# Spectral convolution, normalisation and nearest-codebook lookup added to the input

A Trainium2 kernel in raw Bass, and a series of changes to it. Each change is traced through the code, then its result is given.

A first phase takes cosine transforms of the 256 channel groups and their statistics, a second mixes the kept modes with the weights, and `body_b` then handles the groups in a software pipeline of 16 steps `k` per group. In `body_b` the tensor engine scores codebook pairs and inverts the transform of later groups, the scalar engine evacuates and normalises, the vector engine finds the best pair, and gpsimd gathers table rows into `q` and adds the chosen half to `X`. Of the 16 dot products that choose the half, `sum_products` on the vector engine sums columns 0 to 7 and `sum_product` on the scalar engine sums columns 8 to 15. Every engine runs its own unrolled or `Fori` program. Order between engines comes only from counted semaphores, waited through `need` or a direct `wait_ge`.

## The inputs

The reference program's inputs, by name, type and shape:

~~~text
x: float32 [8, 64, 256, 256]
L0_conv_weights1: float32 [64, 64, 32, 32]
L0_conv_weights2: float32 [64, 64, 32, 32]
L1_conv_embeddings: float32 [64, 1024]
~~~

## The kernel

This version passes the check below.

~~~python
from contextlib import ExitStack
import numpy as np
import concourse.bass as bass
from concourse import mybir
ALU = mybir.AluOpType
ACT = mybir.ActivationFunctionType
AX_X = mybir.AxisListType.X
F32 = mybir.dt.float32
F16 = mybir.dt.float16
I32 = mybir.dt.int32
U32 = mybir.dt.uint32
RMAX = bass.bass_isa.ReduceOp.max
P = 128
B, C, H, W = 8, 64, 256, 256
CG = 2
NG = B * C // CG
U = 8
NI = NG // U
T2 = H // P
MX, MY = 64, 32
HALF = MX // 2 * MY
CH = 128
NCH = HALF // CH
KX = CH // MY
CB = 512 // C
NB = MY // CB
WI = 16
WO = C // WI
D = 64
K = 1024
NP = K // 2
NT = CG * H * W // D // P
ROW = 3 * D + 4
TA = 8
DC = float((2 * (H - 1)) * (2 * (W - 1)))
EPS = 1e-5
E_SCALE = 2.0 ** 14
Y_SCALE = 2.0 ** 7
ONE = 2.0 ** 15
class Group:
    def __init__(self, i, r):
        self.i, self.r = i, r
        self.n = U * i + r
        self.buf8, self.buf4, self.buf2 = r % 8, r % 4, r % 2
    def visit(self, size):
        return U // size * self.i + self.r // size
    def exists(self):
        return not isinstance(self.n, int) or 0 <= self.n < NG
class Pair:
    def __init__(self, i, r):
        self.i, self.r = i, r
        self.n = U // 2 * i + r
        self.buf4, self.buf2 = r % 4, r % 2
    def visit(self, size):
        return U // 2 // size * self.i + self.r // size
    def exists(self):
        return not isinstance(self.n, int) or 0 <= self.n < NG // 2
    def group(self, half):
        return Group(self.i, 2 * self.r + half)
def need(eng, sem, count):
    if not isinstance(count, int) or count > 0:
        eng.wait_ge(sem, count)
def program(nc, x, w1, w2, emb, c_fh, c_fw, c_ih, c_iw, c_id, c_gm, c_rm, out):
    spec = nc.dram_tensor("spec", [B, C, MX * MY], F32, kind="Internal").ap()
    mixed = nc.dram_tensor("mixed", [NG, MX, CG * MY], F32, kind="Internal").ap()
    table = nc.dram_tensor("table", [NP, ROW], F32, kind="Internal").ap()
    x_g = x.rearrange("b (g i) (p t) w -> (b g) p i (t w)", i=CG, t=T2)
    out_g = out.rearrange("b (g i) (p t) w -> (b g) p i (t w)", i=CG, t=T2)
    spec_g = spec.rearrange("b (g i) (x y) -> (b g) x i y", i=CG, y=MY)
    spec_c = spec.rearrange("b c m -> c b m")
    mixed_b = mixed.rearrange("(b g) x f -> b g x f", b=B)
    w_m = [w.rearrange("i o x y -> i o (x y)") for w in (w1, w2)]
    with ExitStack() as ctx:
        def sb(name, shape, dt=F32):
            return ctx.enter_context(nc.sbuf_tensor(name, shape, dt))
        def sem(name):
            return ctx.enter_context(nc.semaphore(name))
        bank = [ctx.enter_context(nc.psum_tensor(f"bank{n}", [P, 512], F32)) for n in range(6)]
        conv = ctx.enter_context(nc.psum_tensor("conv", [P, T2, 512], F32))
        bank += [conv[:, t] for t in range(T2)]
        fh = sb("fh", [P, T2, MX])
        fw = sb("fw", [P, 2, MY])
        ih = sb("ih", [MX, T2 * P])
        iw = sb("iw", [CG * MY, CG * W])
        ident = sb("ident", [P, P])
        gmask = sb("gmask", [P, C // CG])
        rmask = sb("rmask", [P, 3])
        avg = sb("avg", [P, P])
        ones = sb("ones", [D, P])
        mhalf = sb("mhalf", [P, B])
        avg_all = sb("avg_all", [P, P])
        consts = ((fh, c_fh), (fw, c_fw), (ih, c_ih), (iw, c_iw), (ident, c_id), (gmask, c_gm), (rmask, c_rm))
        E = sb("E", [P, NP, 2])
        S = sb("S", [P, 2, NP])
        S2 = sb("S2", [P, 2, NP])
        eh = sb("eh", [P, 2, NP], F16)
        el = sb("el", [P, 2, NP], F16)
        part = sb("part", [P, 2, NP], F16)
        tb = sb("tb", [P, 4, ROW])
        tsq = sb("tsq", [P, 4, 2, D])
        tnorm = sb("tnorm", [P, 4, 2])
        sc = sb("sc", [P, 9])
        amax0, amax, inv_a, inv_s, ymul, ymulh, bscale, escale, ymuln = (sc[:, n:n + 1] for n in range(9))
        X = sb("X", [P, 8, CG * T2 * W])
        st = sb("st", [P, U, 2, 6])
        mvs = sb("mvs", [P, U, 2])
        mv_all = sb("mv_all", [P, NG, 2])
        dev_all = sb("dev_all", [P, NG])
        mean_all = sb("mean_all", [P, NG])
        sel8 = sb("sel8", [P, B, C // CG])
        v_c = sb("v_c", [P, B])
        r_c = sb("r_c", [P, B])
        m_c = sb("m_c", [P, B])
        dc_fix = sb("dc_fix", [C, B])
        Us = sb("Us", [2 * MX, 2, 512])
        UTs = sb("UTs", [P, 2, 512])
        Fs = sb("Fs", [2 * MX, 4, CG * MY])
        arena = sb("arena", [P, 2 * C * CH])
        Wc = arena[:].rearrange("p (v o m) -> p v o m", v=2, o=C)
        taken = [0]
        def from_arena(*dims):
            size = int(np.prod(dims))
            taken[0] += size
            assert taken[0] <= 2 * C * CH
            names = "abc"[:len(dims)]
            return arena[:, taken[0] - size:taken[0]].rearrange(
                f"p ({' '.join(names)}) -> p {' '.join(names)}", **dict(zip(names, dims)))
        Xc = sb("Xc", [P, 2, B, CH])
        Xb = sb("Xb", [P, 2, CH, 2 * B])
        Oc = sb("Oc", [P, 2, C, MY])
        M = sb("M", [MX, 2, CG * MY])
        Ts = sb("Ts", [CG * MY, T2 * P])
        sums = sb("sums", [P, 2])
        squares = sb("squares", [P, CG * T2 * W], F16)
        small = sb("small", [P, 8])
        delta2, ve, rs, rr, rrn, nb = (small[:, n:n + 1] for n in range(6))
        mean1 = sb("mean1", [P, 2])
        YS = sb("YS", [P, NT, 2 * D], F16)
        Y = from_arena(4, NT, D)
        t1 = sb("t1", [P, 2, NT, P], F16)
        t2 = sb("t2", [P, 2, NT, P], F16)
        R = from_arena(4, NP)
        Fm = from_arena(4, NP)
        mx = sb("mx", [P, 4])
        idx = sb("idx", [P, 2, NT, 8], U32)
        q = from_arena(2, NT, ROW)
        prod = from_arena(NT, D)
        dot = sb("dot", [P, NT])
        odd = sb("odd", [P, NT], I32)
        consts_in = sem("consts_in")
        emb_in = sem("emb_in")
        held = {n: sem(f"held_{n}") for n in ("pe", "act", "dve", "pool", "sp")}
        dve_step = sem("dve_step")
        ids_ready = sem("ids_ready")
        amax_in = sem("amax_in")
        amax_all = sem("amax_all")
        esq_in = sem("esq_in")
        esq_done = sem("esq_done")
        tab_tr = sem("tab_tr")
        tab_ready = sem("tab_ready")
        tab_out = sem("tab_out")
        codes_ready = sem("codes_ready")
        xa_in = [sem(f"xa_in{n}") for n in range(U)]
        a_h, a_u, a_tr, a_ut, a_w, a_f = (sem(n) for n in ("a_h", "a_u", "a_tr", "a_ut", "a_w", "a_f"))
        a_bn, a_mv, a_mvc = (sem(n) for n in ("a_bn", "a_mv", "a_mvc"))
        fs_out = [sem(f"fs_out{n}") for n in range(4)]
        s_mean, s_dev, s_var, s_ve, s_rstd = (sem(n) for n in ("s_mean", "s_dev", "s_var", "s_ve", "s_rstd"))
        w_in = [sem(f"w_in{n}") for n in range(2)]
        xs_in = [sem(f"xs_in{n}") for n in range(2)]
        m_x, m_mm, m_ev = (sem(n) for n in ("m_x", "m_mm", "m_ev"))
        o_out = [sem(f"o_out{n}") for n in range(2)]
        x_in = [sem(f"x_in{n}") for n in range(8)]
        m_in = [sem(f"m_in{n}") for n in range(2)]
        y_out = [sem(f"y_out{n}") for n in range(8)]
        gath = [sem(f"gath{n}") for n in range(4)]
        b_inv, b_t, b_conv, b_x1, b_sq, b_st, b_delta2, b_ve, b_rs, b_rr, b_nb = (
            sem("b_" + n) for n in "inv t conv x1 sq st delta2 ve rs rr nb".split())
        b_y, b_yl, b_sc, b_rl, b_ttr, b_mi, b_p, b_red, b_dot, b_sel, b_pr, b_fin = (
            sem("b_" + n) for n in "y yl sc rl ttr mi p red dot sel pr fin".split())
        turned = [sem(f"turned{n}") for n in range(2)]
        t2_in = [sem(f"t2_in{n}") for n in range(2)]
        def hold(eng, name, count):
            if not isinstance(count, int):
                eng.sem_inc(held[name], 1)
        block = ctx.enter_context(nc.Block())
        @block.sync
        def _(sp):
            sp.dma_start(E[0:D], emb.rearrange("d (j e) -> d j e", e=2)).then_inc(emb_in, 16)
            sp.dma_start(E[D:P], emb.rearrange("d (j e) -> d j e", e=2)).then_inc(emb_in, 16)
            for tile, src in consts:
                sp.dma_start(tile[:], src).then_inc(consts_in, 16)
            def load_weights(c, v, outs=slice(0, C)):
                for n in range(2):
                    sp.dma_start(Wc[64 * n:64 * n + 64, v, outs],
                                 w_m[n][:, outs, bass.ds(c * CH, CH)]).then_inc(w_in[v], 16)
            def group_a(g):
                if g.r % 2 == 0:
                    need(sp, a_h, Pair(g.i, g.r // 2).n - 3)
                    hold(sp, "sp", g.n)
                need(sp, a_bn, g.n - 7)
                sp.dma_start(X[:, g.buf8].rearrange("p (i f) -> p i f", i=CG), x_g[g.n]).then_inc(xa_in[g.buf8], 16)
            def store_a(p):
                need(sp, a_f, p.n + 1)
                hold(sp, "sp", p.n)
                for half in range(2):
                    sp.dma_start(spec_g[p.group(half).n],
                                 Fs[half * MX:(half + 1) * MX, p.buf4].rearrange("x (i y) -> x i y", i=CG)
                                 ).then_inc(fs_out[p.buf4], 16)
            def body_a(i):
                for r in range(U):
                    group_a(Group(i, r))
                    if r % 2 == 1 and Pair(i, r // 2 - 5).exists():
                        store_a(Pair(i, r // 2 - 5))
            body_a(0)
            body_a(1)
            for v in range(2):
                load_weights(v, v, slice(0, WO))
            with sp.Fori(2, WI + 1) as i:
                body_a(i)
                for v in range(2):
                    load_weights(v, v, bass.ds((i - 1) * WO, WO))
            with sp.Fori(WI + 1, NI) as i:
                body_a(i)
            for r in range(-1, U // 2):
                store_a(Pair(NI - 1, r))
            sp.wait_ge(tab_ready, 1)
            sp.dma_start(table.rearrange("(c p) w -> p c w", p=P), tb[:]).then_inc(tab_out, 16)
            for n in range(4):
                sp.wait_ge(fs_out[n], 32 * NI)
            def load_m(i, v):
                c = 2 * i + v
                need(sp, m_x, c - 1)
                for n in range(2):
                    sp.dma_start(Xc[64 * n:64 * n + 64, v],
                                 spec_c[:, :, bass.ds(c * CH + n * HALF, CH)]).then_inc(xs_in[v], 16)
                if not (isinstance(i, int) and i == 0):
                    need(sp, m_mm, NB * (c - 1))
                    load_weights(c, v)
            load_m(0, 0)
            load_m(0, 1)
            with sp.Fori(1, NCH // 2) as i:
                for v in range(2):
                    load_m(i, v)
            def load_x(g):
                need(sp, y_out[g.buf8], 16 * g.visit(8))
                sp.dma_start(X[:, g.buf8].rearrange("p (i f) -> p i f", i=CG), x_g[g.n]).then_inc(x_in[g.buf8], 16)
            def load_modes(g):
                need(sp, b_inv, g.n - 1)
                sp.dma_start(M[:, g.buf2], mixed[g.n]).then_inc(m_in[g.buf2], 16)
            def store_y(g):
                need(sp, b_fin, g.n + 1)
                sp.dma_start(out_g[g.n], X[:, g.buf8].rearrange("p (i f) -> p i f", i=CG)).then_inc(y_out[g.buf8], 16)
            sp.wait_ge(a_h, NG // 2)
            sp.wait_ge(a_bn, NG)
            for r in range(5):
                load_x(Group(0, r))
            for n in range(2):
                sp.wait_ge(o_out[n], 32 * KX * (NCH // 2))
            for r in range(3):
                load_modes(Group(0, r))
            def turn_y(g):
                need(sp, b_yl, g.n + 1)
                hold(sp, "sp", g.n)
                need(sp, b_sc, NT * (g.n - 1))
                hold(sp, "sp", g.n)
                sp.dma_start_transpose(t1[:, g.buf2], YS[:].rearrange("p k f -> p (k f)")).then_inc(turned[g.buf2], 16)
            def copy_yh(g):
                need(sp, turned[g.buf2], 16 * (g.visit(2) + 1))
                sp.dma_start(t2[0:D, g.buf2], t1[0:D, g.buf2]).then_inc(t2_in[g.buf2], 16)
            load_modes(Group(0, 3))
            turn_y(Group(0, 0))
            copy_yh(Group(0, 0))
            def body(i):
                for r in range(U):
                    if Group(i, r + 5).exists():
                        load_x(Group(i, r + 5))
                    if Group(i, r + 4).exists():
                        load_modes(Group(i, r + 4))
                    if Group(i, r + 1).exists():
                        turn_y(Group(i, r + 1))
                        copy_yh(Group(i, r + 1))
                    if Group(i, r - 1).exists():
                        store_y(Group(i, r - 1))
            body(0)
            with sp.Fori(1, NI - 1) as i:
                body(i)
            body(NI - 1)
            store_y(Group(NI - 1, U - 1))
            for n in range(U):
                sp.wait_ge(y_out[n], 16 * NI)
        @block.tensor
        def _(pe):
            pe.wait_ge(consts_in, 16 * len(consts))
            pe.wait_ge(ids_ready, 1)
            pe.wait_ge(esq_in, 1)
            for e in range(2):
                last = nc.tensor.matmul(bank[e][:], ones[:], S2[0:D, e], start=True, stop=True)
            last.then_inc(esq_done, 1)
            for c in range(4):
                for e in range(2):
                    last = nc.tensor.transpose(bank[2][:, (2 * c + e) * D:(2 * c + e + 1) * D],
                                               E[0:D, c * P:(c + 1) * P, e], ident[0:D, 0:D])
            last.then_inc(tab_tr, 1)
            pe.wait_ge(codes_ready, 1)
            def dct_h(p):
                for half in range(2):
                    g = p.group(half)
                    need(pe, xa_in[g.buf8], 16 * (g.visit(8) + 1))
                need(pe, a_u, p.n - 1)
                for t in range(T2):
                    for half in range(2):
                        xg = X[:, p.group(half).buf8].rearrange("p (i t w) -> p t i w", i=CG, t=T2)
                        last = nc.tensor.matmul(bank[p.buf2][half * MX:(half + 1) * MX], fh[:, t], xg[:, t],
                                                start=t == 0, stop=t == T2 - 1, tile_position=(0, half * MX))
                last.then_inc(a_h, 1)
            def turn(p):
                need(pe, a_u, p.n + 1)
                need(pe, a_ut, p.n - 1)
                for wc in range(2):
                    for i in range(CG):
                        last = nc.tensor.transpose(bank[2 + p.buf2][:, (2 * wc + i) * P:(2 * wc + i + 1) * P],
                                                   Us[:, p.buf2, i * W + wc * P:i * W + (wc + 1) * P], ident[:])
                last.then_inc(a_tr, 1)
            def dct_w(p):
                need(pe, a_ut, p.n + 1)
                need(pe, a_f, p.n - 1)
                for i in range(CG):
                    for wc in range(2):
                        last = nc.tensor.matmul(bank[4 + p.buf2][:, i * MY:(i + 1) * MY],
                                                UTs[:, p.buf2, (2 * wc + i) * P:(2 * wc + i + 1) * P],
                                                fw[:, wc], start=wc == 0, stop=wc == 1)
                last.then_inc(a_w, 1)
            def body_a(i):
                for r in range(U // 2):
                    dct_h(Pair(i, r))
                    if Pair(i, r - 2).exists():
                        dct_w(Pair(i, r - 2))
                    if Pair(i, r - 1).exists():
                        turn(Pair(i, r - 1))
            body_a(0)
            with pe.Fori(1, NI) as i:
                body_a(i)
            dct_w(Pair(NI - 1, U // 2 - 2))
            turn(Pair(NI - 1, U // 2 - 1))
            dct_w(Pair(NI - 1, U // 2 - 1))
            pe.wait_ge(a_mvc, NI)
            nc.tensor.matmul(bank[6][:, 0:NG], avg[:], mv_all[:, :, 0], start=True, stop=True).then_inc(s_mean, 1)
            pe.wait_ge(s_dev, 1)
            nc.tensor.matmul(bank[7][:, 0:NG], avg[:], dev_all[:], start=True, stop=True).then_inc(s_var, 1)
            pe.wait_ge(a_ut, NG // 2)
            pe.wait_ge(a_f, NG // 2)
            def mix(i, v):
                c = 2 * i + v
                need(pe, w_in[v], 32 * (WI + i))
                need(pe, m_x, c + 1)
                for bk in range(NB):
                    need(pe, m_ev, NB * (c - 2) + bk + 1)
                    hold(pe, "pe", i)
                    for j in range(KX):
                        for n in range(CB):
                            m = j * MY + bk * CB + n
                            last = nc.tensor.matmul(bank[NB * v + bk][32 * j:32 * j + 2 * B, n * C:(n + 1) * C],
                                                    Xb[:, v, m], Wc[:, v, :, m], start=True, stop=True,
                                                    tile_position=(0, 32 * j))
                    last.then_inc(m_mm, 1)
            mix(0, 0)
            mix(0, 1)
            with pe.Fori(1, NCH // 2) as i:
                for v in range(2):
                    mix(i, v)
            pe.wait_ge(m_ev, NB * NCH)
            def inverse_h(g):
                need(pe, m_in[g.buf2], 16 * (g.visit(2) + 1))
                need(pe, b_x1, g.n)
                hold(pe, "pe", g.n)
                nc.tensor.matmul(conv[0:CG * MY, 1, 0:T2 * P], M[:, g.buf2], ih[:], start=True,
                                 stop=True).then_inc(b_inv, 1)
            def add_x(g, t):
                if t == 0:
                    need(pe, x_in[g.buf8], 16 * (g.visit(8) + 1))
                    need(pe, b_t, g.n + 1)
                    need(pe, b_ve, g.n)
                    hold(pe, "pe", g.n)
                xg = X[:, g.buf8].rearrange("p (i t w) -> p t i w", i=CG, t=T2)
                nc.tensor.matmul(conv[:, t].rearrange("p (i w) -> p i w", i=CG), ident[:], xg[:, t],
                                 start=True, stop=False)
            def inverse_w(g, t):
                nc.tensor.matmul(conv[:, t], Ts[:, t * P:(t + 1) * P], iw[:],
                                 start=False, stop=True).then_inc(b_conv, 1)
            def statistics(g):
                need(pe, b_sq, g.n + 1)
                nc.tensor.matmul(conv[:, 0, 0:2], avg_all[:], sums[:], start=True, stop=True).then_inc(b_st, 1)
            def scores(g, k):
                n = NT * g.n + k
                if k == 0:
                    need(pe, t2_in[g.buf2], 16 * (g.visit(2) + 1))
                    hold(pe, "pe", g.n)
                need(pe, b_ttr, n - 3)
                need(pe, b_rl, n - 1)
                for rows, tile, codes in ((P, t1, eh), (D + 3, t2, el)):
                    for e in range(2):
                        last = nc.tensor.matmul(bank[4 + k % 2 if e else k % 4][:], tile[0:rows, g.buf2, k],
                                                codes[0:rows, e], start=rows == P, stop=rows != P)
                last.then_inc(b_sc, 1)
            def body_b(i):
                for r in range(U):
                    g, three, four = Group(i, r), Group(i, r + 3), Group(i, r + 4)
                    for k in range(NT):
                        scores(g, k)
                        if three.exists():
                            if k == 1:
                                add_x(three, 0)
                            if k == 2:
                                inverse_w(three, 0)
                            if k == 3:
                                add_x(three, 1)
                            if k == 4:
                                inverse_w(three, 1)
                            if k == 10:
                                statistics(three)
                        if four.exists() and k == 13:
                            inverse_h(four)
            for r in range(3):
                inverse_h(Group(0, r))
                for t in range(T2):
                    add_x(Group(0, r), t)
                    inverse_w(Group(0, r), t)
                statistics(Group(0, r))
            inverse_h(Group(0, 3))
            body_b(0)
            with pe.Fori(1, NI - 1) as i:
                body_b(i)
            body_b(NI - 1)
        @block.scalar
        def _(act):
            def take_u(p):
                need(act, a_h, p.n + 1)
                need(act, a_tr, p.n - 1)
                nc.scalar.copy(Us[:, p.buf2], bank[p.buf2][:]).then_inc(a_u, 1)
            def take_ut(p):
                need(act, a_tr, p.n + 1)
                need(act, a_w, p.n - 1)
                hold(act, "act", p.n)
                nc.scalar.copy(UTs[:, p.buf2], bank[2 + p.buf2][:]).then_inc(a_ut, 1)
            def take_f(p):
                need(act, a_w, p.n + 1)
                need(act, fs_out[p.buf4], 32 * p.visit(4))
                nc.scalar.copy(Fs[:, p.buf4], bank[4 + p.buf2][:, 0:CG * MY]).then_inc(a_f, 1)
            def body_a(i):
                for r in range(U // 2):
                    take_u(Pair(i, r))
                    if Pair(i, r - 2).exists():
                        take_f(Pair(i, r - 2))
                    if Pair(i, r - 1).exists():
                        take_ut(Pair(i, r - 1))
            body_a(0)
            with act.Fori(1, NI) as i:
                body_a(i)
            take_f(Pair(NI - 1, U // 2 - 2))
            take_ut(Pair(NI - 1, U // 2 - 1))
            take_f(Pair(NI - 1, U // 2 - 1))
            def take_mix(i, v):
                c = 2 * i + v
                need(act, o_out[v], 32 * KX * i)
                for bk in range(NB):
                    need(act, m_mm, NB * c + bk + 1)
                    nc.scalar.copy(Oc[:, v, :, CB * bk:CB * (bk + 1)].rearrange("p o m -> p m o"),
                                   bank[NB * v + bk][:].rearrange("p (m o) -> p m o", m=CB)).then_inc(m_ev, 1)
                act.wait_ge(m_ev, NB * (c + 1))
                for n in range(2):
                    for j in range(KX):
                        act.dma_start(mixed_b[:, :, bass.ds(c * KX + j + n * MX // 2, 1)],
                                      Oc[32 * j + n * B:32 * j + (n + 1) * B, v].rearrange(
                                          "b (g i) y -> b g (i y)", i=CG).unsqueeze(2)).then_inc(o_out[v], 16)
            take_mix(0, 0)
            take_mix(0, 1)
            with act.Fori(1, NCH // 2) as i:
                for v in range(2):
                    take_mix(i, v)
            def take_t(g):
                need(act, b_inv, g.n + 1)
                need(act, b_conv, T2 * g.n)
                nc.scalar.copy(Ts[:], conv[0:CG * MY, 1, 0:T2 * P]).then_inc(b_t, 1)
            def take_x(g):
                need(act, b_conv, T2 * (g.n + 1))
                need(act, b_st, g.n)
                hold(act, "act", g.n)
                nc.scalar.activation(X[:, g.buf8].rearrange("p (i t w) -> p t i w", i=CG, t=T2),
                                     conv[:].rearrange("p t (i w) -> p t i w", i=CG), ACT.Identity,
                                     accum_out=sums[:, 0:1]).then_inc(b_x1, 1)
            def square_sum(g):
                need(act, b_x1, g.n + 1)
                nc.scalar.activation(squares[:], X[:, g.buf8], ACT.Square, scale=-1.0,
                                     bias=mean_all[:, bass.ds(g.n, 1)], accum_out=sums[:, 1:2]).then_inc(b_sq, 1)
            def delta2_of(g):
                need(act, b_st, g.n + 1)
                need(act, b_ve, g.n)
                hold(act, "act", g.n)
                nc.scalar.copy(mean1[:, g.buf2:g.buf2 + 1], conv[:, 0, 0:1])
                nc.scalar.activation(delta2, conv[:, 0, 0:1], ACT.Square, scale=-1.0,
                                     bias=mean_all[:, bass.ds(g.n, 1)]).then_inc(b_delta2, 1)
            def scale_of(g):
                need(act, b_rs, g.n + 1)
                need(act, b_y, g.n)
                hold(act, "act", g.n)
                nc.scalar.activation(rr, rs, ACT.Identity, scale=ymul)
                nc.scalar.activation(rrn, rs, ACT.Identity, scale=ymuln).then_inc(b_rr, 1)
            def bias_of(g):
                need(act, b_rr, g.n + 1)
                nc.scalar.activation(nb, mean1[:, g.buf2:g.buf2 + 1], ACT.Identity, scale=rrn).then_inc(b_nb, 1)
            def high_half(g):
                need(act, b_nb, g.n + 1)
                need(act, turned[1 - g.buf2], 16 * Group(g.i, g.r + 1).visit(2))
                hold(act, "act", g.n)
                xg = X[:, g.buf8].rearrange("p (k d) -> p k d", d=D)
                nc.scalar.activation(YS[:, :, 0:D], xg, ACT.Identity, bias=nb, scale=rr)
            def normalise(g):
                need(act, b_p, g.n - 3)
                xg = X[:, g.buf8].rearrange("p (k d) -> p k d", d=D)
                nc.scalar.activation(Y[:, g.buf4], xg, ACT.Identity, bias=nb, scale=rr).then_inc(b_y, 1)
            def sum_product(g, k):
                need(act, b_p, g.n + 1)
                if k == NT - TA:
                    need(act, b_sel, g.n)
                    hold(act, "act", g.n)
                nc.scalar.activation(prod[:, k], prod[:, k], ACT.Identity,
                                     accum_out=dot[:, k:k + 1]).then_inc(b_dot, 1)
            def relu(g, k):
                n = NT * g.n + k
                need(act, b_sc, n + 1)
                need(act, b_ttr, n - 3)
                nc.scalar.activation(R[:, k % 4], bank[4 + k % 2][:], ACT.Relu).then_inc(b_rl, 1)
            def body_b(i):
                for r in range(U):
                    g, before, one, two, three = (Group(i, r + n) for n in (0, -1, 1, 2, 3))
                    for k in range(NT):
                        relu(g, k)
                        if before.exists() and 8 <= k < 8 + TA // 2:
                            for n in range(2):
                                sum_product(before, NT - TA + 2 * (k - 8) + n)
                        if one.exists():
                            if k == 1:
                                high_half(one)
                            if k == 3:
                                normalise(one)
                        if two.exists():
                            if k == 13:
                                scale_of(two)
                            if k == 14:
                                bias_of(two)
                        if three.exists():
                            if k == 0:
                                take_t(three)
                            if k == 6:
                                take_x(three)
                            if k == 8:
                                square_sum(three)
                            if k == 11:
                                delta2_of(three)
            act.wait_ge(codes_ready, 1)
            for r in range(3):
                take_t(Group(0, r))
                take_x(Group(0, r))
                square_sum(Group(0, r))
                delta2_of(Group(0, r))
                if r < 2:
                    scale_of(Group(0, r))
                    bias_of(Group(0, r))
                if r == 0:
                    high_half(Group(0, 0))
                    normalise(Group(0, 0))
            body_b(0)
            with act.Fori(1, NI - 1) as i:
                body_b(i)
            body_b(NI - 1)
            for k in range(NT - TA, NT):
                sum_product(Group(NI - 1, U - 1), k)
        @block.vector
        def _(dve):
            steps = [0]
            def then(ins):
                steps[0] += 1
                ins.then_inc(dve_step, 1)
                dve.wait_ge(dve_step, steps[0])
            V = nc.vector
            for n in range(8):
                V.memset(bank[n][:], 0.0)
            V.memset(avg[:], 1.0 / P)
            V.memset(avg_all[:], 1.0 / (P * CG * T2 * W))
            V.memset(ones[:], 1.0)
            V.memset(mhalf[:], -0.5)
            V.memset(t2[D:P], ONE)
            V.memset(Xb[:], 0.0)
            V.memset(tb[:], 0.0)
            dve.wait_ge(consts_in, 16 * len(consts))
            dve.sem_inc(ids_ready, 1)
            dve.wait_ge(emb_in, 32)
            Ef = E[:].rearrange("p j e -> p (j e)")
            V.tensor_reduce(amax0, Ef, AX_X, ALU.max, apply_absolute_value=True).then_inc(amax_in, 1)
            V.tensor_tensor(S2[:].rearrange("p e j -> p j e"), E[:], E[:], ALU.mult).then_inc(esq_in, 1)
            dve.wait_ge(amax_all, 1)
            then(V.tensor_scalar(amax, amax, 1e-30, None, ALU.max))
            then(V.reciprocal(inv_a, amax))
            then(V.tensor_scalar(inv_s, amax, 1.0 / 16.0, 1.0, ALU.mult, ALU.max))
            then(V.reciprocal(inv_s, inv_s))
            V.tensor_scalar(ymul, inv_s, Y_SCALE, None, ALU.mult)
            V.tensor_scalar(ymuln, inv_s, -Y_SCALE, None, ALU.mult)
            V.tensor_scalar(ymulh, inv_s, Y_SCALE / 2, None, ALU.mult)
            V.tensor_scalar(escale, inv_a, E_SCALE, None, ALU.mult)
            then(V.scalar_tensor_tensor(bscale, inv_a, -Y_SCALE * E_SCALE / 2 / ONE, inv_s, ALU.mult, ALU.mult))
            then(V.tensor_tensor(S[:, 1], E[:, :, 1], E[:, :, 0], ALU.subtract))
            V.tensor_scalar(S[:, 0], E[:, :, 0], escale, None, ALU.mult)
            then(V.tensor_scalar(S[:, 1], S[:, 1], escale, None, ALU.mult))
            then(V.tensor_copy(eh[:], S[:]))
            then(V.tensor_tensor(el[0:D], S[0:D], eh[0:D], ALU.subtract))
            dve.wait_ge(esq_done, 1)
            then(V.tensor_copy(S[:, 0], bank[0][:]))
            then(V.tensor_tensor(S[:, 1], bank[1][:], S[:, 0], ALU.subtract))
            then(V.tensor_scalar(S[:], S[:], bscale, None, ALU.mult))
            for n in range(3):
                then(V.tensor_copy(part[:], S[:]))
                if n == 0:
                    then(V.tensor_scalar(el[D:P], part[D:P], rmask[D:P, 0:1], None, ALU.mult))
                else:
                    then(V.scalar_tensor_tensor(el[D:P], part[D:P], rmask[D:P, n:n + 1], el[D:P], ALU.mult, ALU.add))
                if n < 2:
                    then(V.tensor_tensor(S[:], S[:], part[:], ALU.subtract))
            dve.wait_ge(tab_tr, 1)
            tt = bank[2][:].rearrange("p (c e d) -> p c e d", c=4, e=2)
            V.tensor_copy(tb[:, :, 0:D], tt[:, :, 0])
            then(V.tensor_copy(tb[:, :, D:2 * D], tt[:, :, 1]))
            V.tensor_tensor(tb[:, :, 2 * D:3 * D], tb[:, :, D:2 * D], tb[:, :, 0:D], ALU.subtract)
            te = tb[:, :, 0:2 * D].rearrange("p c (e d) -> p c e d", e=2)
            then(V.tensor_tensor(tsq[:], te, te, ALU.mult))
            then(V.tensor_reduce(tnorm[:], tsq[:], AX_X, ALU.add))
            then(V.tensor_tensor(tnorm[:, :, 0], tnorm[:, :, 1], tnorm[:, :, 0], ALU.subtract))
            then(V.tensor_scalar(tb[:, :, 3 * D], tnorm[:, :, 0], ymulh, None, ALU.mult))
            dve.sem_inc(tab_ready, 1)
            dve.sem_inc(codes_ready, 2)
            def stats(g):
                need(dve, xa_in[g.buf8], 16 * (g.visit(8) + 1))
                for n in range(2):
                    last = V.bn_stats(st[:, g.buf8, n], X[:, g.buf8, 512 * n:512 * (n + 1)])
                last.then_inc(a_bn, 1)
            def join(g):
                need(dve, a_bn, g.n + 1)
                need(dve, a_mvc, g.visit(8))
                hold(dve, "dve", g.n)
                V.bn_aggr(mvs[:, g.buf8], st[:, g.buf8]).then_inc(a_mv, 1)
            def body_a(i):
                for r in range(U // 2):
                    for half in range(2):
                        stats(Pair(i, r).group(half))
                    for half in range(2):
                        join(Pair(i, r).group(half))
                need(dve, a_mv, U * (i + 1))
                V.tensor_copy(mv_all[:, bass.ds(U * i, U), :], mvs[:]).then_inc(a_mvc, 1)
            body_a(0)
            with dve.Fori(1, NI) as i:
                body_a(i)
            dve.wait_ge(s_mean, 1)
            then(V.tensor_copy(mean_all[:], bank[6][:, 0:NG]))
            then(V.tensor_tensor(dev_all[:], mv_all[:, :, 0], mean_all[:], ALU.subtract))
            then(V.tensor_tensor(dev_all[:], dev_all[:], dev_all[:], ALU.mult))
            V.tensor_tensor(dev_all[:], dev_all[:], mv_all[:, :, 1], ALU.add).then_inc(s_dev, 1)
            gm = gmask[:].unsqueeze(1).broadcast_to([P, B, C // CG])
            then(V.tensor_tensor(sel8[:], mean_all[:].rearrange("p (b g) -> p b g", b=B), gm, ALU.mult))
            then(V.tensor_reduce(m_c[:], sel8[:], AX_X, ALU.add))
            dve.wait_ge(s_var, 1)
            then(V.tensor_tensor(sel8[:], bank[7][:, 0:NG].rearrange("p (b g) -> p b g", b=B), gm, ALU.mult))
            then(V.tensor_reduce(v_c[:], sel8[:], AX_X, ALU.add))
            V.tensor_scalar(v_c[:], v_c[:], EPS, None, ALU.add).then_inc(s_ve, 1)
            dve.wait_ge(s_rstd, 1)
            then(V.scalar_tensor_tensor(dc_fix[:], m_c[0:C], DC, r_c[0:C], ALU.mult, ALU.mult))
            def scale(i, v):
                c = 2 * i + v
                need(dve, xs_in[v], 32 * (i + 1))
                need(dve, m_mm, NB * (c - 1))
                for n in range(2):
                    half = slice(64 * n, 64 * n + 64)
                    last = V.tensor_tensor(Xb[half, v, :, n * B:(n + 1) * B],
                                           Xc[half, v].rearrange("p b m -> p m b"),
                                           r_c[half].unsqueeze(1).broadcast_to([64, CH, B]), ALU.mult)
                if isinstance(i, int) and c == 0:
                    then(last)
                    last = V.tensor_tensor(Xb[0:C, v, 0, 0:B], Xb[0:C, v, 0, 0:B], dc_fix[:], ALU.subtract)
                last.then_inc(m_x, 1)
            scale(0, 0)
            scale(0, 1)
            with dve.Fori(1, NCH // 2) as i:
                for v in range(2):
                    scale(i, v)
            def variance_of(g):
                need(dve, b_delta2, g.n + 1)
                need(dve, b_rs, g.n)
                hold(dve, "dve", g.n)
                V.scalar_tensor_tensor(ve, conv[:, 0, 1:2], EPS, delta2, ALU.add, ALU.subtract).then_inc(b_ve, 1)
            def best(g, k):
                n = NT * g.n + k
                need(dve, b_rl, n + 1)
                need(dve, b_mi, n - 3)
                need(dve, b_ttr, n)
                hold(dve, "dve", g.n)
                V.tensor_tensor_reduce(out=Fm[:, k % 4], in0=bank[k % 4][:], in1=R[:, k % 4], scale=1.0,
                                       scalar=-3.0e38, op0=ALU.add, op1=ALU.max,
                                       accum_out=mx[:, k % 4:k % 4 + 1]).then_inc(b_ttr, 1)
            def find(g, k):
                if k == 0:
                    two = Group(g.i, g.r - 2)
                    need(dve, gath[two.buf4], 16 * NT * (two.visit(4) + 1))
                    hold(dve, "dve", g.n)
                V.max_index(idx[:, g.buf2, k], mx[:, k % 4:k % 4 + 1].broadcast_to([P, 8]),
                            Fm[:, k % 4]).then_inc(b_mi, 1)
            def low_half(g):
                need(dve, b_y, g.n + 1)
                hold(dve, "dve", g.n)
                V.tensor_tensor(YS[:, :, D:2 * D], Y[:, g.buf4], YS[:, :, 0:D], ALU.subtract).then_inc(b_yl, 1)
            def products(g):
                need(dve, gath[g.buf4], 16 * NT * (g.visit(4) + 1))
                need(dve, b_dot, TA * g.n)
                hold(dve, "dve", g.n)
                V.tensor_tensor(prod[:], q[:, g.buf2, :, 2 * D:3 * D], Y[:, g.buf4], ALU.mult).then_inc(b_p, 1)
            def sum_products(g):
                need(dve, b_p, g.n + 1)
                V.tensor_reduce(dot[:, 0:NT - TA], prod[:, 0:NT - TA], AX_X, ALU.add).then_inc(b_red, 1)
            def choose(g):
                need(dve, b_red, g.n + 1)
                need(dve, b_dot, TA * (g.n + 1))
                hold(dve, "dve", g.n)
                V.tensor_tensor(odd[:], dot[:], q[:, g.buf2, :, 3 * D], ALU.is_gt).then_inc(b_sel, 1)
            def settle(g):
                need(dve, b_sel, g.n + 1)
                hold(dve, "dve", g.n)
                V.copy_predicated(q[:, g.buf2, :, 0:D], odd[:].unsqueeze(2).broadcast_to([P, NT, D]),
                                  q[:, g.buf2, :, D:2 * D]).then_inc(b_pr, 1)
            def small_step(g, k, at):
                before, one, three = (Group(g.i, g.r + n) for n in (-1, 1, 3))
                slot = 2 * k + at
                if before.exists():
                    if slot == 14:
                        products(before)
                    if slot == 16:
                        sum_products(before)
                    if slot == 24:
                        choose(before)
                    if slot == 25:
                        settle(before)
                if one.exists() and slot == 10:
                    low_half(one)
                if three.exists():
                    if slot == 23:
                        variance_of(three)
            def body_b(i):
                for r in range(U):
                    g, before = Group(i, r), Group(i, r - 1)
                    for k in range(NT):
                        best(g, k)
                        small_step(g, k, 0)
                        if k > 0:
                            find(g, k - 1)
                        elif before.exists():
                            find(before, NT - 1)
                        small_step(g, k, 1)
            for r in range(3):
                variance_of(Group(0, r))
                if r == 0:
                    low_half(Group(0, 0))
            body_b(0)
            with dve.Fori(1, NI - 1) as i:
                body_b(i)
            body_b(NI - 1)
            last = Group(NI - 1, U - 1)
            dve.wait_ge(b_ttr, NT * NG)
            find(last, NT - 1)
            products(last)
            sum_products(last)
            choose(last)
            settle(last)
        @block.gpsimd
        def _(pool):
            G = nc.gpsimd
            pool.wait_ge(amax_in, 1)
            G.partition_all_reduce(amax, amax0, P, RMAX).then_inc(amax_all, 1)
            pool.wait_ge(s_ve, 1)
            G.tensor_tensor(r_c[:], v_c[:], mhalf[:], ALU.pow).then_inc(s_rstd, 1)
            def inverse_deviation(g):
                need(pool, b_ve, g.n + 1)
                need(pool, b_rr, g.n)
                G.tensor_tensor(rs, ve, mhalf[:, 0:1], ALU.pow).then_inc(b_rs, 1)
            def gather(g, k):
                need(pool, b_mi, NT * g.n + k + 1)
                if k == 0:
                    need(pool, b_fin, g.n - 1)
                hold(pool, "pool", g.n)
                G.indirect_dma_start(out=q[:, g.buf2, k], out_offset=None, in_=table,
                                     in_offset=bass.IndirectOffsetOnAxis(ap=idx[:, g.buf2, k, 0:1], axis=0)
                                     ).then_inc(gath[g.buf4], 16)
            def finish(g):
                need(pool, b_pr, g.n + 1)
                xg = X[:, g.buf8].rearrange("p (k d) -> p k d", d=D)
                G.tensor_tensor(xg, xg, q[:, g.buf2, :, 0:D], ALU.add).then_inc(b_fin, 1)
            def body_b(i):
                for r in range(U):
                    g, before = Group(i, r), Group(i, r - 1)
                    three = Group(i, r + 3)
                    for k in range(NT):
                        gather(g, k)
                        if before.exists() and k == 12:
                            finish(before)
                        if three.exists() and k == 13:
                            inverse_deviation(three)
            pool.wait_ge(tab_out, 16)
            inverse_deviation(Group(0, 0))
            inverse_deviation(Group(0, 1))
            inverse_deviation(Group(0, 2))
            body_b(0)
            with pool.Fori(1, NI - 1) as i:
                body_b(i)
            body_b(NI - 1)
            finish(Group(NI - 1, U - 1))
def shape_constants():
    def cosines(freq, pos, n, weight_of):
        ends = (weight_of == 0) | (weight_of == n - 1)
        return np.cos(np.pi * np.multiply.outer(pos, freq) / (n - 1)) * np.where(ends, 1.0, 2.0)
    kx = np.concatenate([np.arange(MX // 2), np.arange(H - MX // 2, H)])
    ky = np.arange(MY)
    h, w = np.arange(H), np.arange(W)
    fh = cosines(kx, h, H, h[:, None]).reshape(P, T2, MX)
    fw = cosines(ky, w, W, w[:, None]).reshape(2, P, MY).transpose(1, 0, 2)
    ih = cosines(kx, h, H, kx[None, :]).reshape(P, T2, MX).transpose(2, 1, 0).reshape(MX, T2 * P)
    iw = np.kron(np.eye(CG), cosines(ky, w, W, ky[None, :]).T)
    gm = (np.arange(P)[:, None] % C) // CG == np.arange(C // CG)[None, :]
    rm = np.arange(P)[:, None] == D + np.arange(3)[None, :]
    return [np.ascontiguousarray(a, dtype=np.float32) for a in (fh, fw, ih, iw, np.eye(P), gm, rm)]
def kernel(x, L0_conv_weights1, L0_conv_weights2, L1_conv_embeddings):
    import concourse.bacc as bacc
    from concourse.bass_utils import run_bass_kernel_spmd
    nc = bacc.Bacc("TRN2", target_bir_lowering=False, num_devices=1)
    given = [x, L0_conv_weights1, L0_conv_weights2, L1_conv_embeddings] + shape_constants()
    names = ["x", "w1", "w2", "emb", "c_fh", "c_fw", "c_ih", "c_iw", "c_id", "c_gm", "c_rm"]
    arrays = {n: np.ascontiguousarray(a) for n, a in zip(names, given)}
    args = [nc.dram_tensor(n, a.shape, F32, kind="ExternalInput").ap() for n, a in arrays.items()]
    args.append(nc.dram_tensor("y", (B, C, H, W), F32, kind="ExternalOutput").ap())
    program(nc, *args)
    return run_bass_kernel_spmd(nc, [arrays], core_ids=[0]).results[0]["y"]
~~~

## The check

Each version is built for the chip and then run in the instruction-level simulator with its race detector on. The run must end, and the outputs must be finite and agree with the reference within bounds. A version can fail by a data race (a PSUM bank conflict among them), a semaphore race, a deadlock, NaN or inf, wrong values, a read of memory that it has not written, or a refusal by the build. The simulator fills memory that was never written with NaN and refuses most reads of bytes that still belong to an earlier tile.

## Change 1, to the kernel above

~~~diff
--- before.py
+++ after.py
@@ -535,27 +535,27 @@
                     g, before, one, two, three = (Group(i, r + n) for n in (0, -1, 1, 2, 3))
                     for k in range(NT):
                         relu(g, k)
-                        if before.exists() and 8 <= k < 8 + TA // 2:
+                        if before.exists() and k in (10, 12, 13, 14):
                             for n in range(2):
-                                sum_product(before, NT - TA + 2 * (k - 8) + n)
+                                sum_product(before, NT - TA + 2 * (10, 12, 13, 14).index(k) + n)
                         if one.exists():
-                            if k == 1:
+                            if k == 0:
                                 high_half(one)
-                            if k == 3:
+                            if k == 2:
                                 normalise(one)
                         if two.exists():
-                            if k == 13:
+                            if k == 8:
                                 scale_of(two)
-                            if k == 14:
+                            if k == 8:
                                 bias_of(two)
                         if three.exists():
-                            if k == 0:
+                            if k == 1:
                                 take_t(three)
-                            if k == 6:
+                            if k == 9:
                                 take_x(three)
-                            if k == 8:
+                            if k == 11:
                                 square_sum(three)
-                            if k == 11:
+                            if k == 15:
                                 delta2_of(three)
             act.wait_ge(codes_ready, 1)
             for r in range(3):
@@ -737,18 +737,18 @@
                 before, one, three = (Group(g.i, g.r + n) for n in (-1, 1, 3))
                 slot = 2 * k + at
                 if before.exists():
+                    if slot == 12:
+                        products(before)
                     if slot == 14:
-                        products(before)
-                    if slot == 16:
                         sum_products(before)
-                    if slot == 24:
+                    if slot == 29:
                         choose(before)
-                    if slot == 25:
+                    if slot == 30:
                         settle(before)
-                if one.exists() and slot == 10:
+                if one.exists() and slot == 7:
                     low_half(one)
                 if three.exists():
-                    if slot == 23:
+                    if slot == 31:
                         variance_of(three)
             def body_b(i):
                 for r in range(U):
@@ -805,9 +805,9 @@
                     three = Group(i, r + 3)
                     for k in range(NT):
                         gather(g, k)
-                        if before.exists() and k == 12:
+                        if before.exists() and k == 14:
                             finish(before)
-                        if three.exists() and k == 13:
+                        if three.exists() and k == 15:
                             inverse_deviation(three)
             pool.wait_ge(tab_out, 16)
             inverse_deviation(Group(0, 0))
~~~

The change moves scalar, vector and gpsimd steps of `body_b` to other values of `k` and `slot`, and leaves the tensor engine's `body_b` as it was. Two things are to be checked: whether `choose` at slot 29 can receive its `b_dot` count from `sum_product` at its new steps, and whether `statistics` at `k == 10` can receive `b_sq` from `square_sum` at `k == 11`.

The eight `sum_product` calls now come in pairs at `k` = 10, 12, 13 and 14, the last pair directly after `relu(g, 14)`. They wait on `b_p`, raised by `products` at slot 12, and on the previous group's `b_sel`. `choose` at slot 29 follows `best(g, 14)`, which needs nothing from the scalar engine past `relu(g, 14)`. Nothing those calls need lies behind `choose`, so its count can arrive.

In group 0, `three` is group 3. The tensor engine issues `scores(g, 10)` and then `statistics(three)`, whose `need(pe, b_sq, g.n + 1)` asks for 4. The three prologue groups have given 3. The fourth comes from `square_sum(three)` at `k == 11`, which the scalar engine issues after `relu(g, 11)`.

That relu waits `need(act, b_sc, n + 1)`, which is 12, and `scores` for `k` = 0 to 10 have given 11. The twelfth belongs to `scores(g, 11)`, which stands behind `statistics` on the tensor engine. Each engine waits for the other, and `best(g, 11)` then stops on `b_rl`: a deadlock.

Verdict: it deadlocks.

Result: the version deadlocked.

~~~text
DeadlockException: Deadlock detected!
simulate(): machine quiescent with 9 timeline(s) still parked — deadlock:
  Core 0: ACT waits for PE, PE waits for ACT.
  The program has branches, so an instruction said to be still to come may never run.
  Core 0: ACT is stuck at I-5109 (EventSemaphore, just before kernel.py:532): b_sc (Sem187) is 11 and must be >= 12. PE I-1856 (Matmult, kernel.py:402) would add 1, but comes 5 instructions after I-1850, where PE is stuck; 372 more instructions would add to it.
  Core 0: PE is stuck at I-1850 (Matmult, kernel.py:392): b_sq (Sem178) is 3 and must be >= 4. ACT I-5112 (Activation, kernel.py:493) would add 1, but comes 2 instructions after I-5109, where ACT is stuck; 20 more instructions would add to it.
[cut]
~~~

## Change 2, to the kernel above

~~~diff
--- before.py
+++ after.py
@@ -408,17 +408,17 @@
                     for k in range(NT):
                         scores(g, k)
                         if three.exists():
-                            if k == 1:
+                            if k == 4:
                                 add_x(three, 0)
-                            if k == 2:
+                            if k == 5:
                                 inverse_w(three, 0)
-                            if k == 3:
+                            if k == 6:
                                 add_x(three, 1)
-                            if k == 4:
+                            if k == 7:
                                 inverse_w(three, 1)
-                            if k == 10:
+                            if k == 14:
                                 statistics(three)
-                        if four.exists() and k == 13:
+                        if four.exists() and k == 15:
                             inverse_h(four)
             for r in range(3):
                 inverse_h(Group(0, r))
@@ -535,27 +535,27 @@
                     g, before, one, two, three = (Group(i, r + n) for n in (0, -1, 1, 2, 3))
                     for k in range(NT):
                         relu(g, k)
-                        if before.exists() and 8 <= k < 8 + TA // 2:
+                        if before.exists() and k in (10, 12, 13, 14):
                             for n in range(2):
-                                sum_product(before, NT - TA + 2 * (k - 8) + n)
+                                sum_product(before, NT - TA + 2 * (10, 12, 13, 14).index(k) + n)
                         if one.exists():
-                            if k == 1:
+                            if k == 0:
                                 high_half(one)
-                            if k == 3:
+                            if k == 2:
                                 normalise(one)
                         if two.exists():
-                            if k == 13:
+                            if k == 8:
                                 scale_of(two)
-                            if k == 14:
+                            if k == 8:
                                 bias_of(two)
                         if three.exists():
-                            if k == 0:
+                            if k == 1:
                                 take_t(three)
-                            if k == 6:
+                            if k == 9:
                                 take_x(three)
-                            if k == 8:
+                            if k == 11:
                                 square_sum(three)
-                            if k == 11:
+                            if k == 15:
                                 delta2_of(three)
             act.wait_ge(codes_ready, 1)
             for r in range(3):
@@ -722,11 +722,9 @@
                 V.tensor_tensor(prod[:], q[:, g.buf2, :, 2 * D:3 * D], Y[:, g.buf4], ALU.mult).then_inc(b_p, 1)
             def sum_products(g):
                 need(dve, b_p, g.n + 1)
-                V.tensor_reduce(dot[:, 0:NT - TA], prod[:, 0:NT - TA], AX_X, ALU.add).then_inc(b_red, 1)
+                V.tensor_reduce(dot[:], prod[:], AX_X, ALU.add).then_inc(b_red, 1)
             def choose(g):
                 need(dve, b_red, g.n + 1)
-                need(dve, b_dot, TA * (g.n + 1))
-                hold(dve, "dve", g.n)
                 V.tensor_tensor(odd[:], dot[:], q[:, g.buf2, :, 3 * D], ALU.is_gt).then_inc(b_sel, 1)
             def settle(g):
                 need(dve, b_sel, g.n + 1)
@@ -737,18 +735,18 @@
                 before, one, three = (Group(g.i, g.r + n) for n in (-1, 1, 3))
                 slot = 2 * k + at
                 if before.exists():
+                    if slot == 12:
+                        products(before)
                     if slot == 14:
-                        products(before)
-                    if slot == 16:
                         sum_products(before)
-                    if slot == 24:
+                    if slot == 29:
                         choose(before)
-                    if slot == 25:
+                    if slot == 30:
                         settle(before)
-                if one.exists() and slot == 10:
+                if one.exists() and slot == 7:
                     low_half(one)
                 if three.exists():
-                    if slot == 23:
+                    if slot == 31:
                         variance_of(three)
             def body_b(i):
                 for r in range(U):
@@ -805,9 +803,9 @@
                     three = Group(i, r + 3)
                     for k in range(NT):
                         gather(g, k)
-                        if before.exists() and k == 12:
+                        if before.exists() and k == 14:
                             finish(before)
-                        if three.exists() and k == 13:
+                        if three.exists() and k == 15:
                             inverse_deviation(three)
             pool.wait_ge(tab_out, 16)
             inverse_deviation(Group(0, 0))
~~~

The change reschedules `body_b` on four engines, widens the `tensor_reduce` in `sum_products` to all of `prod` and `dot`, and drops the `b_dot` wait from `choose`. Two things are to be checked: whether accesses to `prod` and `dot` by `sum_product` and by the vector engine are ordered, and whether `statistics` at `k == 14` can receive `b_sq` from `square_sum` at `k == 11`.

`sum_product` rewrites `prod[:, k]` in place and writes `dot[:, k:k + 1]` for columns 8 to 15. `sum_products` now reads all 16 blocks of `prod` and writes all 16 columns of `dot`. One waits `need(act, b_p, g.n + 1)`, the other `need(dve, b_p, g.n + 1)`; both prove that `products` has finished and nothing after it. At `k` = 10 of group 1, `relu` has also waited for `b_ttr` >= 23, which covers `best` through `k` = 6. The reduce comes later, after `best(g, 7)`, at slot 14, and `b_red` is waited only in `choose`. The scalar write to `prod[:, 8]` is unordered against the reduce's read: a data race. The `Identity` stores back the values it read, but the detector requires an order whatever the values.

`square_sum` at `k == 11` needs nothing from the tensor engine past `scores(g, 11)`, issued before `statistics` at `k == 14`, so `b_sq` arrives. A second fault is `choose` reading `dot` without `b_dot`; slot 29 follows `best(g, 14)`, so it is met after `k` = 10.

Verdict: it fails with a data race.

Result: the version failed with a data race.

~~~text
RaceCondition: Single-core race (core 0)
WRITE(arena) without proper synchronization with prior op READ(arena) which is DVE instruction #955, but this WRITE is only synchronized with DVE instructions through #951.
Prior Instruction I-7987 : DVE TensorReduce wait:S[b_p]>=1 out=[dt.float32@dot_set:[[16, 128], [1, 16]]] in=[dt.float32@arena_set+14464:[[16384, 128], [64, 16], [1, 64]]] op=AluOpType.add axis=AxisListType.X  update:S[b_red]++1
Current Instruction I-5179 : ACT Activation wait:S[b_p]>=1 out=[dt.float32@arena_set+14976:[[16384, 128], [1, 64]], dt.float32@dot_set+8:[[16, 128], [1, 1]]] in=[dt.float32@arena_set+14976:[[16384, 128], [1, 64]], 0, 1, 0] func=ActivationFunctionType.Identity  update:S[b_dot]++1
~~~

## Change 3, to the kernel above

~~~diff
--- before.py
+++ after.py
@@ -408,17 +408,17 @@
                     for k in range(NT):
                         scores(g, k)
                         if three.exists():
-                            if k == 1:
+                            if k == 4:
                                 add_x(three, 0)
-                            if k == 2:
+                            if k == 5:
                                 inverse_w(three, 0)
-                            if k == 3:
+                            if k == 6:
                                 add_x(three, 1)
-                            if k == 4:
+                            if k == 7:
                                 inverse_w(three, 1)
-                            if k == 10:
+                            if k == 14:
                                 statistics(three)
-                        if four.exists() and k == 13:
+                        if four.exists() and k == 15:
                             inverse_h(four)
             for r in range(3):
                 inverse_h(Group(0, r))
@@ -535,27 +535,27 @@
                     g, before, one, two, three = (Group(i, r + n) for n in (0, -1, 1, 2, 3))
                     for k in range(NT):
                         relu(g, k)
-                        if before.exists() and 8 <= k < 8 + TA // 2:
+                        if before.exists() and k in (10, 12, 13, 14):
                             for n in range(2):
-                                sum_product(before, NT - TA + 2 * (k - 8) + n)
+                                sum_product(before, NT - TA + 2 * (10, 12, 13, 14).index(k) + n)
                         if one.exists():
-                            if k == 1:
+                            if k == 0:
                                 high_half(one)
-                            if k == 3:
+                            if k == 2:
                                 normalise(one)
                         if two.exists():
-                            if k == 13:
+                            if k == 8:
                                 scale_of(two)
-                            if k == 14:
+                            if k == 8:
                                 bias_of(two)
                         if three.exists():
-                            if k == 0:
+                            if k == 1:
                                 take_t(three)
-                            if k == 6:
+                            if k == 9:
                                 take_x(three)
-                            if k == 8:
+                            if k == 11:
                                 square_sum(three)
-                            if k == 11:
+                            if k == 15:
                                 delta2_of(three)
             act.wait_ge(codes_ready, 1)
             for r in range(3):
@@ -737,18 +737,18 @@
                 before, one, three = (Group(g.i, g.r + n) for n in (-1, 1, 3))
                 slot = 2 * k + at
                 if before.exists():
+                    if slot == 12:
+                        products(before)
                     if slot == 14:
-                        products(before)
-                    if slot == 16:
                         sum_products(before)
-                    if slot == 24:
+                    if slot == 29:
                         choose(before)
-                    if slot == 25:
+                    if slot == 30:
                         settle(before)
-                if one.exists() and slot == 10:
+                if one.exists() and slot == 7:
                     low_half(one)
                 if three.exists():
-                    if slot == 23:
+                    if slot == 31:
                         variance_of(three)
             def body_b(i):
                 for r in range(U):
@@ -805,9 +805,9 @@
                     three = Group(i, r + 3)
                     for k in range(NT):
                         gather(g, k)
-                        if before.exists() and k == 12:
+                        if before.exists() and k == 14:
                             finish(before)
-                        if three.exists() and k == 13:
+                        if three.exists() and k == 15:
                             inverse_deviation(three)
             pool.wait_ge(tab_out, 16)
             inverse_deviation(Group(0, 0))
~~~

The change moves steps of `body_b` on the tensor, scalar, vector and gpsimd engines to other values of `k` and `slot`, leaving every wait as it was. Two things are to be checked: whether `statistics`, `delta2_of` and `variance_of` at their new steps form no cycle of waits, and whether `settle` at slot 30 can complete before `finish` at `k == 14` needs `b_pr`.

`statistics(three)` at `k == 14` needs `b_sq` from `square_sum` at `k == 11`, behind `relu(g, 11)`, whose `scores(g, 11)` the tensor engine has already issued. `delta2_of` at `k == 15` follows `relu(g, 15)`, and `scores(g, 15)` comes after `statistics`, so its `b_st` is under way. `variance_of` at slot 31 follows `best(g, 15)`, which needs that relu; `delta2_of` is the scalar engine's next step and waits on no vector work behind slot 31. `inverse_deviation(three)` follows `gather(g, 15)`, whose `find(g, 15)` the vector engine issues at `k` = 0 of the next group, and `scale_of` takes that `b_rs` at `k == 8` there. The arrows run one way, with no cycle.

`choose` at slot 29 follows `best(g, 14)` and needs eight `b_dot` increments per group. `sum_product` gives two each at `k` = 10, 12, 13 and 14, the last pair right after `relu(g, 14)`, needing only `products` from slot 12 and the previous group's `b_sel`. `settle` then runs at slot 30, and the vector engine issues `find(g, 14)` after it. On gpsimd, `gather(g, 14)` waits for that `find`, and `finish(before)` comes next. Its `b_pr` therefore belongs to work issued earlier, and `need(pool, b_pr, g.n + 1)` completes.

Verdict: it passes the check.

Result: the version passed the check.

## Change 4, to the kernel above

~~~diff
--- before.py
+++ after.py
@@ -722,11 +722,9 @@
                 V.tensor_tensor(prod[:], q[:, g.buf2, :, 2 * D:3 * D], Y[:, g.buf4], ALU.mult).then_inc(b_p, 1)
             def sum_products(g):
                 need(dve, b_p, g.n + 1)
-                V.tensor_reduce(dot[:, 0:NT - TA], prod[:, 0:NT - TA], AX_X, ALU.add).then_inc(b_red, 1)
+                V.tensor_reduce(dot[:], prod[:], AX_X, ALU.add).then_inc(b_red, 1)
             def choose(g):
                 need(dve, b_red, g.n + 1)
-                need(dve, b_dot, TA * (g.n + 1))
-                hold(dve, "dve", g.n)
                 V.tensor_tensor(odd[:], dot[:], q[:, g.buf2, :, 3 * D], ALU.is_gt).then_inc(b_sel, 1)
             def settle(g):
                 need(dve, b_sel, g.n + 1)
~~~

The change makes `sum_products` reduce all of `prod` into all of `dot` and removes the `b_dot` wait and the `hold` from `choose`, while `sum_product` stays on the scalar engine. Two things are to be checked: whether `sum_product` and `sum_products` are ordered wherever both touch `prod` and `dot`, and whether `choose` reads `dot` only after its last writer has finished.

`sum_product` rewrites `prod[:, k]` in place and puts its sum in `dot[:, k:k + 1]` for columns 8 to 15. `sum_products` now reads all 16 blocks of `prod`. Their waits, `need(act, b_p, g.n + 1)` and `need(dve, b_p, g.n + 1)`, both count `products` at slot 14 and nothing after it. In group 1 the first `sum_product` follows `relu(g, 8)`, whose wait `b_ttr` >= 21 covers `best` through `k` = 4. The reduce stands at slot 16, behind `best(g, 8)`, and `b_red` is waited only by `choose`. So the scalar write to `prod[:, 8]` has no order against the vector read of that block: a data race. Column 8 of `dot`, written by both, is a second unordered pair, in the accumulator output of the same activation. The `Identity` stores back the values it read, but an order is still required.

`choose` keeps only `need(dve, b_red, g.n + 1)`, which counts no scalar write. A remaining tie is `b_rl`, through `best(g, 12)`; slot 24 comes after the race at `k` = 8.

Verdict: it fails with a data race.

Result: the version failed with a data race.

~~~text
RaceCondition: Single-core race (core 0)
WRITE(arena) without proper synchronization with prior op READ(arena) which is DVE instruction #958, but this WRITE is only synchronized with DVE instructions through #954.
Prior Instruction I-7992 : DVE TensorReduce wait:S[b_p]>=1 out=[dt.float32@dot_set:[[16, 128], [1, 16]]] in=[dt.float32@arena_set+14464:[[16384, 128], [64, 16], [1, 64]]] op=AluOpType.add axis=AxisListType.X  update:S[b_red]++1
Current Instruction I-5167 : ACT Activation wait:S[b_p]>=1 out=[dt.float32@arena_set+14976:[[16384, 128], [1, 64]], dt.float32@dot_set+8:[[16, 128], [1, 1]]] in=[dt.float32@arena_set+14976:[[16384, 128], [1, 64]], 0, 1, 0] func=ActivationFunctionType.Identity  update:S[b_dot]++1
~~~

## Change 5, on top of change 3

~~~diff
--- before.py
+++ after.py
@@ -573,8 +573,6 @@
             with act.Fori(1, NI - 1) as i:
                 body_b(i)
             body_b(NI - 1)
-            for k in range(NT - TA, NT):
-                sum_product(Group(NI - 1, U - 1), k)
         @block.vector
         def _(dve):
             steps = [0]
~~~

The change deletes the scalar engine's closing loop, which calls `sum_product` for the last group after `body_b(NI - 1)`. Two things are to be checked: whether `b_dot` still reaches the `TA * (g.n + 1)` for which `choose(last)` waits, and whether columns `NT - TA` to `NT - 1` of `dot` hold the last group's sums when `choose(last)` reads them.

`b_dot` rises by one per `sum_product`, and `body_b` makes eight calls per group, for `before`. In `body_b(0)` at `r` = 0, `before` has `n` = -1 and does not exist. Over 256 groups `before` therefore runs from 0 to 254, which gives 255 · 8 = 2040 increments. The vector engine's `choose(last)` has `g.n` = 255 and waits `need(dve, b_dot, TA * (g.n + 1))`, which is 2048. The scalar engine has no call left after `body_b(NI - 1)`, so eight increments never come.

`choose(last)` stops there, and `settle(last)` behind it never runs, so `b_pr` stays at 255. On gpsimd, `finish(Group(NI - 1, U - 1))` waits for 256 and leaves `b_fin` at 255. The sync engine's `store_y` of that group waits for 256 as well. This is a deadlock.

The second fault lies in `dot`: columns 8 to 15 were last written for group 254. `choose(last)` would read those sums, but its wait stands before the read, so the stop is met first.

Verdict: it deadlocks.

Result: the version deadlocked.

~~~text
DeadlockException: Deadlock detected!
simulate(): machine quiescent with 8 timeline(s) still parked — deadlock:
  The program has branches, so an instruction said to be still to come may never run.
  Core 0: DVE is stuck at I-10689 (TensorTensor, kernel.py:728): b_dot (Sem193) is 2040 and must be >= 2048. Everything found on this core that adds to it has run; ACT I-7556 (Activation, kernel.py:526) is the last in program order.
  Core 0: SP is stuck at I-964 (DMACopy, kernel.py:252): b_fin (Sem196) is 255 and must be >= 256. PL I-12808 (TensorTensor, kernel.py:799) would add 1, but PL is stuck at it.
  Core 0: PL is stuck at I-12808 (TensorTensor, kernel.py:799): b_pr (Sem195) is 255 and must be >= 256. DVE I-10691 (CopyPredicated, kernel.py:732) would add 1, but comes 1 instruction after I-10689, where DVE is stuck.
[cut]
~~~
